# A change to a kernel

A Trainium2 kernel in raw Bass. Each change is traced through the code before it is run; then its result is given, and at the end why.

## The inputs

From the reference program:

~~~python
kernel_name = 'mk_recurrent_d1_jaxref_r8_2f67fb'
~~~

The reference program's inputs, by name, type and shape:

~~~text
L0_attn_x: float32 [4, 512, 128]
L0_attn_W_dkv: float32 [128, 32]
L0_attn_W_uk: float32 [32, 512]
L0_attn_W_uv: float32 [32, 512]
L0_attn_W_dq: float32 [128, 64]
L0_attn_W_uq: float32 [64, 512]
L0_attn_W_qr: float32 [64, 256]
L0_attn_W_kr: float32 [128, 32]
L0_attn_W_out: float32 [512, 128]
L0_attn_idx_wq: float32 [128, 256]
L0_attn_idx_wk: float32 [128, 64]
L0_attn_idx_w: float32 [4]
L0_attn_raw_delta: float32 [16]
L0_ffn_wqkv: float32 [2, 128, 1536]
L0_ffn_q_scale: float32 [2, 64]
L0_ffn_k_scale: float32 [2, 64]
L0_ffn_wo: float32 [2, 512, 128]
L0_ffn_ln_g: float32 [2, 128]
L0_ffn_ln_b: float32 [2, 128]
L0_ffn_w1: float32 [2, 128, 682]
L0_ffn_b1: float32 [2, 682]
L0_ffn_w2: float32 [2, 341, 128]
L0_ffn_b2: float32 [2, 128]
~~~

## The kernel

This version passes the check below. Parts that the changes do not touch are left out, as marked.

~~~python
from contextlib import ExitStack
import numpy as np
import concourse.bass as bass
from concourse import mybir
B, L, D = 4, 512, 128
P = 128
TILES = L // P
WIN = 64
NW_T = P // WIN
CKV, CQ, ROPE, HALF = 32, 64, 32, 16
HEADS, DH = 8, 64
IDX_HEADS = 4
TOPK = 96
FAR = TOPK - WIN
# ... lines 15 to 18 left out
PAIRS = HEADS // 2
SLOTS = 2 * WIN
SCALE = float((DH + ROPE) ** -0.5)
NEG = -1.0e30
RB = 8
GR = P // 32
class Columns:
    def __init__(self):
        self.at, self.n = {}, 0
    def add(self, name, width):
# ... lines 29 to 115 left out
class Region:
    def __init__(self, full):
        self.full, self.jobs, self.read = full, {}, None
    def start(self, pe, job, read, count):
        assert job not in self.jobs, job
        self.jobs[job] = len(self.jobs) + 1
# ... lines 122 to 125 left out
        self.jobs[job] = len(self.jobs) + 1
    def nth(self, job):
        return self.jobs[job]
class Signals:
    def __init__(self, sem):
# ... lines 131 to 171 left out
        self.keys_zeroed = sem("keys_zeroed")
        self.ckvs_ready = sem("ckvs_ready")
        self.qc_ready = sem("qc_ready")
# ... lines 175 to 179 left out
        self.qb_ready = sem("qb_ready")
# ... lines 181 to 188 left out
        self.idx_loaded0 = sem("idx_loaded0")
        self.idx_loaded1 = sem("idx_loaded1")
# ... lines 191 to 195 left out
        self.far_ready = sem("far_ready")
        self.vfar_ready = sem("vfar_ready")
        self.joined = sem("joined")
        self.jmax_ready = sem("jmax_ready")
        self.bias_ready = sem("bias_ready")
        self.jprob_ready = sem("jprob_ready")
        self.jrecip_ready = sem("jrecip_ready")
        self.jnormed = sem("jnormed")
        self.jpT_ready = sem("jpT_ready")
        self.blocks_ready = sem("blocks_ready")
        self.oT_ready = sem("oT_ready")
        self.fT_ready = sem("fT_ready")
        self.out_ready = sem("out_ready")
        self.out_stored = sem("out_stored")
        self.x_full = sem("x_full")
        self.y_full = sem("y_full")
        self.z_full = sem("z_full")
        self.w_full = sem("w_full")
        self.u_full = sem("u_full")
        self.regions = [self.x_full, self.y_full, self.z_full, self.w_full, self.u_full]
class Core:
    pass
def project(nc, b, k, scope):
    F, U32 = mybir.dt.float32, mybir.dt.uint32
    ALU, ACT, AX = mybir.AluOpType, mybir.ActivationFunctionType, mybir.AxisListType
    a, C, W = k.sems, k.C, k.W
    def sb(name, shape, dt=F):
        return k.sb(name, shape, dt, scope)
# ... lines 224 to 238 left out
    nmax, nbias = sb("nmax", [P, TILES, HEADS]), sb("nbias", [P, TILES, HEADS])
    rsum, rrec = sb("rsum", [P, TILES, HEADS]), sb("rrec", [P, TILES, HEADS])
# ... lines 241 to 245 left out
    rX, rY, rZ = Region(a.x_full), Region(a.y_full), Region(a.z_full)
    rW, rU = Region(a.w_full), Region(a.u_full)
# ... lines 248 to 254 left out
    def tile(i):
        return slice(i * P, (i + 1) * P)
    K, Q = 0, 1
    with nc.Block() as block:
        @block.tensor
        def _(pe):
            mm = nc.tensor.matmul
# ... lines 262 to 268 left out
            mm(k.Y[:, 0, :], W("idxk2"), k.xnT[:, WIN:], start=True, stop=True).then_inc(rY.full, 1)
# ... lines 270 to 272 left out
            last.then_inc(rX.full, 1)
# ... lines 274 to 302 left out
            def spread_k(l, c):
# ... lines 304 to 308 left out
                last.then_inc(rW.full, 1)
# ... lines 310 to 316 left out
            def scores(l, i):
                reg, r = pair(i)
                r.start(pe, f"s{l}.{i}", a.masked_ready, TILES * l + i + 1)
                for h in range(HEADS):
                    for w in range(NW_T):
                        t0 = i * P + w * WIN
# ... lines 323 to 331 left out
            def weigh_values(l, i):
# ... lines 333 to 339 left out
                last.then_inc(rW.full, 1)
            for l in range(LAYERS):
# ... lines 342 to 352 left out
                pe.wait_ge(a.k_ready, PAIRS * (l + 1))
# ... lines 354 to 372 left out
                mm(k.X[:, 0, :], C("mean_ones"), hT[:, WIN:], start=True, stop=True).then_inc(rX.full, 1)
                rY.start(pe, f"var{l}", a.lnh_ready, l + 1)
                pe.wait_ge(a.sqh_ready, l + 1)
                mm(k.Y[:, 0, :], C("mean_ones"), sq[:, 0, :], start=True, stop=True).then_inc(rY.full, 1)
# ... lines 377 to 414 left out
        def _(act):
# ... lines 416 to 451 left out
            def exps(l, i):
                act.wait_ge(a.nbias_ready, TILES * l + i + 1)
                for h in range(HEADS):
                    last = op(S[:, i, h, :], S[:, i, h, :], ACT.Exp, bias=nbias[:, i, h:h + 1],
                              scale=rnorm[:, Q, h // 2, i, h % 2:h % 2 + 1], accum_out=rsum[:, i, h:h + 1])
                last.then_inc(a.prob_ready, 1)
# ... lines 458 to 465 left out
            for l in range(LAYERS):
# ... lines 467 to 487 left out
                op(rn[:, :], lnr[:, :], ACT.Exp, scale=-0.5).then_inc(a.rstdh_ready, 1)
                act.wait_ge(a.hn_ready, l + 1)
                op(hng[:, :], hn[:, :], ACT.Identity, bias=W("lnb", l, 1), scale=W("lng", l, 1)).then_inc(a.hng_ready, 1)
                for j, (off, n) in enumerate(HCH):
                    reg, r = pair(j)
                    act.wait_ge(r.full, r.nth(f"up{l}.{j}"))
                    if j >= 2:
                        act.wait_ge(a.hid_ready, 3 * l + j - 1)
                    op(gl[0:n, j % 2, :], reg[0:n, 0, :], ACT.Gelu, bias=W("b1g", 3 * l + j, 1, rows=n)).then_inc(a.gelu_ready, 1)
# ... lines 497 to 499 left out
        def _(dve):
            ve = nc.vector
            step = [0]
            def link(ins):
                step[0] += 1
                ins.then_inc(a.dve_step, 1)
                dve.wait_ge(a.dve_step, step[0])
# ... lines 507 to 515 left out
            for i in range(TILES):
                ve.tensor_scalar(xn[:, i, :], k.x_in[:, i, :], mv[:, i, 0:1], rstd[:, i:i + 1], ALU.subtract,
                                 ALU.mult).then_inc(a.xn_ready, 1)
# ... lines 519 to 545 left out
            def shift_tokens(src, off):
                link(ve.tensor_copy(hT[0:64, WIN:], src[0:64, off:off + L]))
                ve.tensor_copy(hT[64:128, WIN:], src[64:128, off - 1:off - 1 + L]).then_inc(a.hT_ready, 1)
            def parts(l, n):
# ... lines 550 to 552 left out
                dve.wait_ge(r.full, r.nth(f"qk{l}.{n}"))
# ... lines 554 to 558 left out
                ve.scalar_tensor_tensor(pa[:, n % 2, :], reg[:, 0, :], W("qks", 4 * l + 2 * (1 - which), 1), C(cos),
                                        ALU.mult, ALU.mult).then_inc(a.parts_ready, 1)
            def inverse_norms(l, which):
# ... lines 562 to 564 left out
                if which == Q:
                    ve.reciprocal(r, r).then_inc(a.rn_ready, 1)
# ... lines 567 to 571 left out
            def norm_k(l, c):
                dve.wait_ge(a.ab_ready, 8 * l + c + 1)
                dve.wait_ge(rW.full, rW.nth(f"rk{l}.{c}"))
                link(ve.tensor_tensor(kZ[half(0), c, 0, WIN:], ab[half(0), c, :], k.Wb[half(0), :], ALU.mult))
                ve.tensor_tensor(kZ[half(1), c, 1, WIN:], ab[half(1), c, :], k.Wb[half(1), :], ALU.mult).then_inc(a.k_ready, 1)
            def mask_max(l, i):
                reg, r = pair(i)
                dve.wait_ge(r.full, r.nth(f"s{l}.{i}"))
                ve.tensor_tensor(S[:, i, :, :], reg.rearrange("p a (h s) -> p (a h) s", h=4),
                                 C("mask_f0" if i == 0 else "mask_f").unsqueeze(1).broadcast_to([P, HEADS, SLOTS]),
                                 ALU.add).then_inc(a.masked_ready, 1)
                dve.wait_ge(a.masked_ready, TILES * l + i + 1)
                ve.tensor_reduce(nmax[:, i, :], S[:, i, :, :], AX.X, ALU.max, negate=True).then_inc(a.max_ready, 1)
                dve.wait_ge(a.max_ready, TILES * l + i + 1)
                ve.tensor_tensor(nbias[:, i, :].rearrange("p (c e) -> p c e", e=2),
                                 nmax[:, i, :].rearrange("p (c e) -> p c e", e=2), rnorm[:, Q, :, i, :],
                                 ALU.mult).then_inc(a.nbias_ready, 1)
            def recips(l, i):
                dve.wait_ge(a.prob_ready, TILES * l + i + 1)
                ve.reciprocal(rrec[:, i, :], rsum[:, i, :]).then_inc(a.recip_ready, 1)
            def copy_o(l, i):
                dve.wait_ge(rW.full, rW.nth(f"o{l}.{i}"))
                ve.tensor_copy(oT[:, :, tile(i)], k.Wb.rearrange("p (c t) -> p c t", c=PAIRS)).then_inc(a.o_ready, 1)
            x, off = k.xnT, WIN
            dve.wait_ge(a.xnT_ready, 1)
            for l in range(LAYERS):
# ... lines 598 to 630 left out
                dve.wait_ge(rU.full, rU.nth(f"wo{l}"))
                ve.tensor_tensor(x1[:, 1:], k.Ub, x[:, off:off + L], ALU.add).then_inc(a.x1_ready, 1)
                dve.wait_ge(a.x1_ready, l + 1)
                shift_tokens(x1, 1)
                dve.wait_ge(rX.full, rX.nth(f"mean{l}"))
                ve.tensor_tensor(hc[:, :], hT[:, WIN:], k.X[:, 0, :], ALU.subtract).then_inc(a.hc_ready, 1)
# ... lines 637 to 639 left out
                ve.tensor_tensor(hn[:, :], hc[:, :], rn[:, :], ALU.mult).then_inc(a.hn_ready, 1)
                for j, (o, n) in enumerate(HCH):
                    reg, r = pair(j)
                    dve.wait_ge(r.full, r.nth(f"up{l}.{j}"))
                    dve.wait_ge(a.gelu_ready, 3 * l + j + 1)
                    ve.scalar_tensor_tensor(hid[0:n, j, :], reg[0:n, 1, :], W("b1a", 3 * l + j, 1, rows=n),
                                            gl[0:n, j % 2, :], ALU.add, ALU.mult).then_inc(a.hid_ready, 1)
                dve.wait_ge(rU.full, rU.nth(f"down{l}"))
                ve.scalar_tensor_tensor(x2[:, 1:], k.Ub, W("b2", l, 1), x1[:, 1:], ALU.add, ALU.add).then_inc(a.x2_ready, 1)
                dve.wait_ge(a.x2_ready, l + 1)
                x, off = x2, 1
def latents(nc, b, k, scope):
    F, BF = mybir.dt.float32, mybir.dt.bfloat16
    ALU, ACT = mybir.AluOpType, mybir.ActivationFunctionType
# ... lines 654 to 660 stand in the diff
    qa, krot = sb("qa", [P, 2, L]), sb("krot", [P, L])
    q3s = sb("q3s", [P, 2, 2, 3, L], BF)
    rest = sb("rest", [P, 2, FAR * 32])
    rX, rY, rZ, rW = Region(a.x_full), Region(a.y_full), Region(a.z_full), Region(a.w_full)
    rU = Region(a.u_full)
    SOFT = ("kr", "qr0", "qr1")
    def tile(i):
        return slice(i * P, (i + 1) * P)
    def soft_region(n):
        return (k.X, rX) if n % 2 == 0 else (k.Y, rY)
    def rank_region(j):
        return (k.Y, rY) if j % 2 == 0 else (k.X, rX)
    def xr_parts(j):
# ... lines 674 to 680 stand in the diff
        if s == 0:
            return rest[:, 0, 0:TILES * 32].rearrange("p (i d) -> p i d", d=32)
        if s <= TILES:
            return rest[:, s % 2, :].rearrange("p (r d) -> p r d", d=32)
        return rest[:, s % 2, 0:L]
    with nc.Block() as block:
        @block.tensor
        def _(pe):
            mm = nc.tensor.matmul
# ... lines 690 to 692 left out
            mm(k.X[:, 1, :], W("kr4p"), xnT, start=True, stop=True).then_inc(rX.full, 1)
            rZ.start(pe, "ckv", a.cq_ready, 1)
            mm(k.Z[0:CQ, 1, :], W("dq"), xnT, start=True, stop=True)
            mm(k.Z[:, 0, :], W("dkv4"), xnT, start=True, stop=True).then_inc(rZ.full, 1)
# ... lines 697 to 702 left out
            last.then_inc(rW.full, 1)
            pe.wait_ge(a.cq_ready, 1)
            for c in range(2):
# ... lines 706 to 708 left out
                mm(reg[:, 1, :], W("qrp", c * P, P, rows=CQ), cqT[:, :], start=True, stop=True).then_inc(r.full, 1)
            rU.start(pe, "qc0", a.qc_ready, 1)
            mm(k.Ub, k.m1[:, 0:P], cqT[:, :], start=True, stop=True).then_inc(rU.full, 1)
            rU.start(pe, "qc1", a.qc_ready, 2)
            mm(k.Ub, k.m1[:, P:2 * P], cqT[:, :], start=True, stop=True).then_inc(rU.full, 1)
            pe.wait_ge(a.soft_ready, 1)
            for j in range(TILES):
# ... lines 716 to 722 stand in the diff
        def _(act):
            op = nc.scalar.activation
            def softplus_log(n):
                reg, r = soft_region(n)
                act.wait_ge(r.full, r.nth(SOFT[n]))
# ... lines 728 to 731 left out
                op(mag[:, :, :], mag[:, :, :], ACT.Exp, scale=-1.0).then_inc(a.expn_ready, 1)
                act.wait_ge(a.expn_ready, n + 1)
                op(mag[:, :, :], mag[:, :, :], ACT.Ln, bias=1.0).then_inc(a.log_ready, 1)
            def hi(s):
                if s == 0:
                    act.wait_ge(a.ckvs_ready, 1)
                elif s <= TILES:
                    reg, r = rank_region(s - 1)
                    act.wait_ge(r.full, r.nth(f"xr{s - 1}"))
                elif s <= TILES + 2:
                    act.wait_ge(a.qc_ready, s - TILES)
                else:
                    act.wait_ge(a.qa_ready, s - TILES - 2)
                op(jobs[s][1][0], jobs[s][0], ACT.Copy).then_inc(a.hi_ready, 1)
            def mid(s):
                act.wait_ge(a.rest_ready, s + 1)
                op(jobs[s][1][1], rest_of(s), ACT.Copy).then_inc(a.mid_ready, 1)
# ... lines 749 to 763 stand in the diff
                mid(s - 1)
            mid(len(jobs) - 1)
        @block.gpsimd
        def _(pool):
            tt = nc.gpsimd.tensor_tensor
            for c in range(2):
                pool.wait_ge(a.soft_ready, c + 2)
# ... lines 771 to 777 stand in the diff
            ve = nc.vector
            step = [0]
            def link(ins):
                step[0] += 1
                ins.then_inc(a.l_step, 1)
                dve.wait_ge(a.l_step, step[0])
            def softplus(n):
                reg, r = soft_region(n)
                dve.wait_ge(a.log_ready, n + 1)
                ve.scalar_tensor_tensor(soft[:, n, :, :], reg, 0.0, mag[:, :, :], ALU.max,
                                        ALU.add).then_inc(a.soft_ready, 1)
                dve.wait_ge(a.soft_ready, n + 1)
            def rotate(dst, n, done):
                link(ve.tensor_tensor(prod[:, 0, :], soft[:, n, 0, :], C("tab_a_c"), ALU.mult))
                link(ve.tensor_tensor(prod[:, 1, :], soft[:, n, 1, :], C("tab_a_s"), ALU.mult))
                ve.tensor_tensor(dst, prod[:, 0, :], prod[:, 1, :], ALU.add).then_inc(done, 1)
            def take_hi(s):
                dve.wait_ge(a.hi_ready, s + 1)
                if s >= 2:
                    dve.wait_ge(a.lo_ready, s - 1)
                ve.tensor_tensor(rest_of(s), jobs[s][0], jobs[s][1][0], ALU.subtract).then_inc(a.rest_ready, 1)
# ... lines 799 to 812 stand in the diff
            rotate(qa[:, 0, :], 1, a.qa_ready)
            softplus(2)
            rotate(qa[:, 1, :], 2, a.qa_ready)
# ... lines 816 to 824 left out
        def _(sp):
            sp.wait_ge(a.lo_ready, len(jobs))
            for kind in range(2):
                for c in range(2):
                    sp.dma_start(k.q_scratch[kind, :, c * P:(c + 1) * P, :].rearrange("q p t -> p q t"),
                                 q3s[:, kind, c, :, :]).then_inc(a.q3_stored, 16)
            sp.wait_ge(a.q3_stored, 64)
def attend(nc, b, k, scope):
    F, BF, FH = mybir.dt.float32, mybir.dt.bfloat16, mybir.dt.float16
    ALU, ACT, AX = mybir.AluOpType, mybir.ActivationFunctionType, mybir.AxisListType
    a, C, W = k.sems, k.C, k.W
    def sb(name, shape, dt=F):
        return k.sb(name, shape, dt, scope)
    QTR = FAR // RB
    NF = TILES * QTR
# ... lines 840 to 853 stand in the diff
    fT, o_sb = sb("fT", [P, P]), sb("o_sb", [P, 2, D])
    rX, rY, rZ, rW = Region(a.x_full), Region(a.y_full), Region(a.z_full), Region(a.w_full)
    O2 = k.PS[:, 6:8, :]
    def tile(i):
        return slice(i * P, (i + 1) * P)
    def quad_region(o):
        return (k.Y, rY) if o % 2 == 0 else (k.Z, rZ)
    with nc.Block() as block:
        @block.tensor
        def _(pe):
            mm = nc.tensor.matmul
            def fetch(n):
                i, q = n // QTR, n % QTR
                pe.wait_ge(a.onehot_ready, n + 1)
                rZ.start(pe, f"gc{n}", a.kc_ready, n + 1)
                for e in range(2):
                    for j in range(i + 1):
                        last = mm(k.Z[0:96, e, :], k.CX[:, j, :], onehot[:, n % 2, j, e * 512:(e + 1) * 512],
                                  start=(j == 0), stop=(j == i))
                last.then_inc(rZ.full, 1)
                rY.start(pe, f"gr{n}", a.kr_far_ready, n + 1)
                for r in range(RB):
                    for j in range(i + 1):
                        last = mm(k.Y[0:96, r // 4, (r % 4) * P:(r % 4 + 1) * P], k.XR[:, j, q * RB + r, :],
                                  onehot[:, n % 2, j, r * P:(r + 1) * P], start=(j == 0), stop=(j == i))
                last.then_inc(rY.full, 1)
            def local_scores(i):
                rX.start(pe, f"ls{i}", a.lmasked, i + 1)
                for h in range(HEADS):
                    c, s0 = h // 4, (h % 4) * P
# ... lines 884 to 891 stand in the diff
                r.start(pe, f"fs{i}.{o}", a.far_ready, OCT * i + o + 1)
                if o == 0:
                    pe.wait_ge(a.kc_ready, QTR * (i + 1))
                    pe.wait_ge(a.kr_far_ready, QTR * (i + 1))
# ... lines 896 to 904 stand in the diff
                pe.wait_ge(a.jnormed, i + 1)
                for h in range(HEADS):
                    last = nc.tensor.transpose(k.X[:, h // 4, (h % 4) * P:(h % 4 + 1) * P], SC[:, i % 2, h, 0:SLOTS], C("ident"))
                last.then_inc(rX.full, 1)
            def weigh(i):
                rW.start(pe, f"pv{i}", a.oT_ready, i + 1)
                pe.wait_ge(a.jpT_ready, i + 1)
                pe.wait_ge(a.blocks_ready, i + 1)
                for e in range(2):
                    for w in range(NW_T):
                        mm(O2[0:CKV, e, :].rearrange("p (t g h) -> p t g h", g=GR, h=HEADS)[:, :, 2 * w:2 * w + 2, :],
                           k.ckvS[:, i, w, :],
# ... lines 917 to 923 stand in the diff
            def project_out(i):
                rX.start(pe, f"so{i}", a.fT_ready, i + 1)
                pe.wait_ge(a.oT_ready, i + 1)
                heads = OT[:, :, :].rearrange("p a (t g h) -> p h g (a t)", g=GR, h=HEADS)
                for h in range(HEADS):
# ... lines 929 to 953 stand in the diff
                                     k.q_scratch[kind, :, :, tile(i)].rearrange("q (c d) t -> d (q c) t", d=32)
                                     ).then_inc(a.q3_loaded, 16)
            def load_idx(n):
                i, q = n // QTR, n % QTR
                if n >= 2:
# ... lines 959 to 1014 stand in the diff
            loads = (a.idx_loaded0, a.idx_loaded1)
            step = [0]
            def link(ins):
                step[0] += 1
                ins.then_inc(a.d_step, 1)
                dve.wait_ge(a.d_step, step[0])
            def one_hots(n):
                i = n // QTR
                dve.wait_ge(loads[n % 2], 16 * (n // 2 + 1))
                for j in range(i + 1):
# ... lines 1025 to 1073 stand in the diff
                    dve.wait_ge(a.oT_ready, i)
                for g in range(GR):
# ... lines 1076 to 1087 stand in the diff
    cc, rr, ww, ss = layout()
    top = ExitStack()
    with top:
        def sb(name, shape, dt=F, ctx=top):
            return ctx.enter_context(nc.sbuf_tensor(name, shape, dt))
        def sem(name):
# ... lines 1094 to 1103 stand in the diff
        idx_h = sb("idx_h", [P, TILES, 32], FH)
        def C(name, rows=P):
            return consts[0:rows, cc.at[name][0]:cc.at[name][1]]
        def W(name, lo=0, width=None, r0=0, rows=P):
            s = ww.at[name][0] + lo
            return wts[r0:r0 + rows, s:(ww.at[name][1] if width is None else s + width)]
        PS = top.enter_context(nc.psum_tensor("PS", [P, 8, 512], F))
# ... lines 1111 to 1117 stand in the diff
            def S(name, lo, width):
                s = ss.at[name][0] + lo
                return setw[0:64, s:s + width]
            with nc.Block() as block:
                @block.sync
                def _(sp):
# ... lines 1124 to 1130 stand in the diff
                    for h in range(HEADS):
                        nc.tensor.matmul(PS[0:CQ, 0, h * CKV:(h + 1) * CKV], S("uqT", h * CQ, CQ),
                                         S("ukT", h * CKV, CKV), start=True, stop=True)
                        nc.tensor.matmul(PS[0:CKV, 2 + h // 4, (h % 4) * D:(h % 4 + 1) * D],
                                         S("uvT", h * CKV, CKV), S("out", h * D, D),
                                         start=True, stop=True).then_inc(setup_pe, 1)
                @block.scalar
                def _(act):
                    act.wait_ge(loaded, 64)
                    nc.scalar.activation(sig[:, 0:1], W("delta"), ACT.Sigmoid).then_inc(setup_act, 1)
                    act.wait_ge(setup_act, 1)
                    nc.scalar.activation(sig[:, 1:2], sig[:, 0:1], ACT.Sin, bias=C("negpi"),
                                         scale=float(2 * np.pi)).then_inc(setup_act, 1)
                    nc.scalar.activation(sig[:, 2:3], sig[:, 0:1], ACT.Sin, scale=float(np.pi)).then_inc(setup_act, 1)
                @block.vector
                def _(dve):
                    n = [0]
                    def link(ins):
                        n[0] += 1
                        ins.then_inc(setup_dve, 1)
                        dve.wait_ge(setup_dve, n[0])
                    dve.wait_ge(loaded, 64)
                    link(nc.vector.memset(xnT[:, 0:WIN], 0.0))
                    link(nc.vector.tensor_copy(istack[:, :], C("istack", 96)))
# ... lines 1155 to 1157 left out
                    link(nc.vector.tensor_tensor(sig[:, 5:6], sig[:, 1:2], C("sgn"), ALU.mult))
                    link(nc.vector.tensor_scalar(sig[:, 6:7], sig[:, 5:6], -1.0, None, ALU.mult))
                    cosd, sins, neg_sins = sig[:, 4:5], sig[:, 5:6], sig[:, 6:7]
                    for tab in ("tab_a", "tab_b"):
                        tc, ts = C(tab + "_c"), C(tab + "_s")
                        link(nc.vector.tensor_scalar(tmp_t[:, :], tc, sins, None, ALU.mult))
# ... lines 1164 to 1175 stand in the diff
        k.x_in, k.xnT, k.gate, k.idx_h, k.istack, k.m1, k.mo, k.rot_tab = x_in, xnT, gate, idx_h, istack, m1, mo, rot_tab
        k.x_d, k.out_d, k.scratch, k.q_scratch = x_d, out_d, scratch, q_scratch
        every = []
        def loop_sem(name):
# ... lines 1180 to 1185 left out
                nc.gpsimd.sem_clear(s)
            nc.all_engine_barrier()
        with nc.Fori(0, B) as b:
            with ExitStack() as scope:
# ... lines 1190 to 1197 stand in the diff
                    latents(nc, b, k, scope)
                clear_regions()
                with ExitStack() as scope:
                    attend(nc, b, k, scope)
# ... lines 1202 to 1205 left out
def kernel(**inputs):
# ... lines 1207 to 1212 left out
    consts, rots = constants()
    def rows(m, n=P):
# ... lines 1215 to 1258 left out
~~~

## The check

Each version is built for the chip and then run in the instruction-level simulator with its race detector on. The run must end, and the outputs must be finite and agree with the reference within bounds. A version can fail by a data race, a semaphore race, a deadlock, NaN or inf, wrong values, a read of memory that it has not written, or a refusal by the build. The simulator fills memory that was never written with NaN and refuses most reads of bytes that still belong to an earlier tile. The race detector takes semaphore waits and drains, with what follows from them, as order. Queue order serves between TensorE's matmuls and transposes, except in the row-tile case below; on another engine it does not order a compute instruction's write after an earlier compute instruction's read, whatever the distance. It also counts as data races, when nothing orders them, two engines on one PSUM bank and 32-partition quadrant, reads included; two matmuls from different row tiles of one tiling mode into one bank and quadrant; and two Pool instructions in which different Q7 cores both read or both write the same 16 partitions, the cores being counted from each operand's start partition. A wait on an engine's compute instruction covers its earlier compute instructions. Most reads of SBUF or PSUM bytes last written under another tensor's name are refused, padding included.

## Change 1, to the kernel above

~~~diff
--- before.py
+++ after.py
@@ -654,7 +654,7 @@
     a, C, W = k.sems, k.C, k.W
     def sb(name, shape, dt=F):
         return k.sb(name, shape, dt, scope)
-    cqT = sb("cqT", [CQ, L])
+    cqT, qcT = sb("cqT", [CQ, L]), sb("qcT", [P, 2, L])
     mag, soft = sb("mag", [P, 2, L]), sb("soft", [P, 3, 2, L])
     prod = sb("prod", [P, 2, L])
     pprod = sb("pprod", [P, 2, L])
@@ -674,7 +674,7 @@
         return [k.XR[:, j, :, 32 * q:32 * q + 32] for q in range(3)]
     jobs = [(k.ckvS[:, :, 1, :], [k.CX[:, :, 32 * q:32 * q + 32] for q in range(3)], "r i d")]
     jobs += [(rank_region(j)[0].rearrange("p a (r d) -> p (a r) d", d=32), xr_parts(j), None) for j in range(TILES)]
-    jobs += [(k.qcT[:, c, :], [q3s[:, 0, c, q, :] for q in range(3)], None) for c in range(2)]
+    jobs += [(qcT[:, c, :], [q3s[:, 0, c, q, :] for q in range(3)], None) for c in range(2)]
     jobs += [(qa[:, c, :], [q3s[:, 1, c, q, :] for q in range(3)], None) for c in range(2)]
     def rest_of(s):
         src = jobs[s][0]
@@ -716,7 +716,7 @@
                 reg, r = rank_region(j)
                 r.start(pe, f"xr{j}", a.rest_ready, j + 2)
                 for e in range(2):
-                    last = mm(reg[:, e, :], soft[0:32, 0, 0, tile(j)], k.rot_tab[:, e * 512:(e + 1) * 512],
+                    last = mm(reg[:, e, :], soft[32:64, 0, 0, tile(j)], k.rot_tab[:, e * 512:(e + 1) * 512],
                               start=True, stop=True)
                 last.then_inc(r.full, 1)
         @block.scalar
@@ -749,15 +749,17 @@
             softplus_log(0)
             act.wait_ge(rZ.full, rZ.nth("ckv"))
             act.wait_ge(a.keys_zeroed, 1)
-            for g in range(GR):
-                rows = slice(32 * g, 32 * g + 32)
-                op(k.key_c[rows, g, WIN:], k.Z[rows, 0, :], ACT.Copy)
+            for e in range(2):
+                rows = slice(32 * e, 32 * e + 32)
+                op(k.key[rows, e, WIN:], k.Z[rows, 0, :], ACT.Copy)
             op(cqT[:, :], k.Z[0:CQ, 1, :], ACT.Copy).then_inc(a.cq_ready, 1)
             softplus_log(1)
             softplus_log(2)
             for c in range(2):
                 act.wait_ge(rU.full, rU.nth(f"qc{c}"))
-                op(k.qcT[:, c, :], k.Ub, ACT.Copy).then_inc(a.qc_ready, 1)
+                for e in range(2):
+                    op(k.q_loc[0:64, 2 * c + e, :], k.PS[64 * e:64 * e + 64, 7, :], ACT.Copy)
+                op(qcT[:, c, :], k.Ub, ACT.Copy).then_inc(a.qc_ready, 1)
             hi(0)
             for s in range(1, len(jobs)):
                 hi(s)
@@ -771,7 +773,10 @@
                 tt(pprod[:, 0, :], soft[:, c + 1, 0, :], C("tab_b_c"), ALU.mult).then_inc(a.pool_prod, 1)
                 tt(pprod[:, 1, :], soft[:, c + 1, 1, :], C("tab_b_s"), ALU.mult).then_inc(a.pool_prod, 1)
                 pool.wait_ge(a.pool_prod, 2 * c + 2)
-                tt(k.qrB[:, c, :], pprod[:, 0, :], pprod[:, 1, :], ALU.add).then_inc(a.qb_ready, 1)
+                for e in range(2):
+                    rows = slice(64 * e, 64 * e + 64)
+                    last = tt(k.q_loc[64:128, 2 * c + e, :], pprod[rows, 0, :], pprod[rows, 1, :], ALU.add)
+                last.then_inc(a.qb_ready, 1)
                 pool.wait_ge(a.qb_ready, c + 1)
         @block.vector
         def _(dve):
@@ -799,14 +804,14 @@
             def lo(s):
                 dve.wait_ge(a.mid_ready, s + 1)
                 ve.tensor_tensor(jobs[s][1][2], rest_of(s), jobs[s][1][1], ALU.subtract).then_inc(a.lo_ready, 1)
-            link(ve.memset(k.key_r[:, :, :], 0.0))
-            ve.memset(k.key_c[:, :, :], 0.0).then_inc(a.keys_zeroed, 1)
+            ve.memset(k.key[:, :, :], 0.0).then_inc(a.keys_zeroed, 1)
+            dve.wait_ge(a.keys_zeroed, 1)
             softplus(0)
             rotate(krot[:, :], 0, a.krT_ready)
             dve.wait_ge(a.krT_ready, 1)
-            for g in range(GR):
-                rows = slice(32 * g, 32 * g + 32)
-                link(ve.tensor_copy(k.key_r[rows, g, WIN:], krot[rows, :]))
+            for e in range(2):
+                rows = slice(64 + 32 * e, 64 + 32 * e + 32)
+                link(ve.tensor_copy(k.key[rows, e, WIN:], krot[rows, :]))
             dve.wait_ge(rW.full, rW.nth("ckvs"))
             ve.tensor_copy(k.ckvS[:, :, :, :], k.Wb[:, 0:TILES * NW_T * 32].rearrange("p (i w d) -> p i w d", w=NW_T, d=32)).then_inc(a.ckvs_ready, 1)
             softplus(1)
@@ -840,14 +845,14 @@
     OCT = 4
     idxb = sb("idxb", [P, 2, RB * P], FH)
     onehot = sb("onehot", [P, 2, TILES, RB * P], BF)
-    KC, KR = sb("KC", [96, 32, P], BF), sb("KR", [96, 32, P], BF)
+    KC, KR = sb("KC", [96, 2, 32, P], BF), sb("KR", [96, 2, 32, P], BF)
     q3 = sb("q3", [96, 2, 24, P], BF)
-    V = sb("V", [P, 32, CKV])
+    V = sb("V", [P, 2, 32, CKV])
     J = SLOTS + FAR
     SC = sb("SC", [P, 2, HEADS, J])
     SN = sb("SN", [P, HEADS, 32])
-    nmax, bias = sb("jmax", [P, HEADS]), sb("jbias", [P, HEADS])
-    rsum, rrec = sb("jsum", [P, HEADS]), sb("jrec", [P, HEADS])
+    nmax, bias = sb("jmax", [P, 2, HEADS]), sb("jbias", [P, 2, HEADS])
+    rsum, rrec = sb("jsum", [P, 2, HEADS]), sb("jrec", [P, 2, HEADS])
     PT, PN = sb("PT", [P, HEADS, P]), sb("PN", [P, HEADS, 32])
     PB = sb("PB", [P, 32, GR, HEADS])
     OT = sb("OT", [CKV, 2, 512])
@@ -884,8 +889,7 @@
                     for w in range(NW_T):
                         t0 = i * P + w * WIN
                         out = k.X[64 * w:64 * w + 64, c, s0:s0 + P]
-                        mm(out, k.qcT[:, c, t0:t0 + WIN], k.key_c[:, h % 4, t0:t0 + SLOTS], start=True, stop=False)
-                        last = mm(out, k.qrB[:, c, t0:t0 + WIN], k.key_r[:, h % 4, t0:t0 + SLOTS], start=False, stop=True)
+                        last = mm(out, k.q_loc[:, h // 2, t0:t0 + WIN], k.key[:, h % 2, t0:t0 + SLOTS], start=True, stop=True)
                 last.then_inc(rX.full, 1)
             def far_scores(i, o):
                 reg, r = quad_region(o)
@@ -896,9 +900,9 @@
                     pe.wait_ge(a.q3_loaded, 96 * (i + 1))
                 for q in range(8):
                     t, out = 8 * o + q, reg[:, q // 4, (q % 4) * P:(q % 4 + 1) * P]
-                    mm(out[:, 96:P], KC[:, t, :], k.istack[:, :], start=True, stop=True)
-                    mm(out[:, 0:96], KC[:, t, :], q3[:, 0, :, t::32], start=True, stop=False)
-                    last = mm(out[:, 0:96], KR[:, t, :], q3[:, 1, :, t::32], start=False, stop=True)
+                    mm(out[:, 96:P], KC[:, i % 2, t, :], k.istack[:, :], start=True, stop=True)
+                    mm(out[:, 0:96], KC[:, i % 2, t, :], q3[:, 0, :, t::32], start=True, stop=False)
+                    last = mm(out[:, 0:96], KR[:, i % 2, t, :], q3[:, 1, :, t::32], start=False, stop=True)
                 last.then_inc(r.full, 1)
             def probs_T(i):
                 rX.start(pe, f"lt{i}", a.jpT_ready, i + 1)
@@ -917,7 +921,7 @@
                            PT[:, :, :].rearrange("p h (g t) -> p t g h", g=GR)[:, 16 * e:16 * e + 16, 2 * w:2 * w + 2, :],
                            start=(w == 0), stop=False, skip_group_check=True)
                     for t in range(16 * e, 16 * e + 16):
-                        last = mm(O2[0:CKV, e, (t % 16) * 32:(t % 16 + 1) * 32], V[:, t, :],
+                        last = mm(O2[0:CKV, e, (t % 16) * 32:(t % 16 + 1) * 32], V[:, i % 2, t, :],
                                   PB[:, t, :, :].rearrange("p g h -> p (g h)"), start=False, stop=True,
                                   skip_group_check=True)
                 last.then_inc(rW.full, 1)
@@ -929,25 +933,47 @@
                     last = mm(k.X[:, 0, 0:P], k.mo[:, h * D:(h + 1) * D], heads[:, h, :, :],
                               start=(h == 0), stop=(h == HEADS - 1))
                 last.then_inc(rX.full, 1)
+            def turn_back(i):
                 rX.start(pe, f"fin{i}", a.out_ready, i + 1)
                 pe.wait_ge(a.fT_ready, i + 1)
                 nc.tensor.transpose(k.X[:, 1, 0:P], fT[:, :], C("ident")).then_inc(rX.full, 1)
             for n in range(QTR):
                 fetch(n)
+            local_scores(0)
             for i in range(TILES):
-                local_scores(i)
-                for o in range(OCT):
-                    far_scores(i, o)
+                nxt = QTR * (i + 1)
+                far_scores(i, 0)
                 if i + 1 < TILES:
-                    for n in range(QTR * (i + 1), QTR * (i + 2)):
-                        fetch(n)
-                probs_T(i)
-                weigh(i)
-                project_out(i)
+                    fetch(nxt)
+                far_scores(i, 1)
+                if i + 1 < TILES:
+                    fetch(nxt + 1)
+                if i:
+                    probs_T(i - 1)
+                far_scores(i, 2)
+                if i + 1 < TILES:
+                    fetch(nxt + 2)
+                if i:
+                    weigh(i - 1)
+                far_scores(i, 3)
+                if i:
+                    project_out(i - 1)
+                if i + 1 < TILES:
+                    fetch(nxt + 3)
+                if i:
+                    turn_back(i - 1)
+                if i + 1 < TILES:
+                    local_scores(i + 1)
+            probs_T(TILES - 1)
+            weigh(TILES - 1)
+            project_out(TILES - 1)
+            turn_back(TILES - 1)
         @block.sync
         def _(sp):
             loads = (a.idx_loaded0, a.idx_loaded1)
             def load_q3(i):
+                if i:
+                    sp.wait_ge(a.far_ready, OCT * i)
                 for kind in range(2):
                     for part in range(3):
                         sp.dma_start(q3[32 * part:32 * part + 32, kind, :, :],
@@ -959,56 +985,70 @@
                     sp.wait_ge(a.onehot_ready, n - 1)
                 sp.dma_start(idxb[:, n % 2, :].rearrange("p (r t) -> p r t", r=RB),
                              k.scratch[q * RB:(q + 1) * RB, tile(i)].partition_broadcast(P)).then_inc(loads[n % 2], 16)
+            def store(i):
+                sp.wait_ge(a.out_ready, i + 1)
+                sp.dma_start(k.out_d[bass.ds(b, 1), tile(i), :].rearrange("a p d -> (a p) d"), o_sb[:, i % 2, :]).then_inc(a.out_stored, 16)
             load_idx(0)
             load_idx(1)
             load_q3(0)
             for n in range(2, QTR + 2):
                 load_idx(n)
             for i in range(TILES):
+                for n in range(QTR * (i + 1) + 2, min(QTR * (i + 2) + 2, NF)):
+                    load_idx(n)
                 if i + 1 < TILES:
-                    sp.wait_ge(a.far_ready, OCT * (i + 1))
                     load_q3(i + 1)
-                    for n in range(QTR * (i + 1) + 2, min(QTR * (i + 2) + 2, NF)):
-                        load_idx(n)
-                sp.wait_ge(a.out_ready, i + 1)
-                sp.dma_start(k.out_d[bass.ds(b, 1), tile(i), :].rearrange("a p d -> (a p) d"), o_sb[:, i % 2, :]).then_inc(a.out_stored, 16)
+                if i:
+                    store(i - 1)
+            store(TILES - 1)
             sp.wait_ge(a.out_stored, 16 * TILES)
         @block.gpsimd
         def _(pool):
             for i in range(TILES):
                 pool.wait_ge(a.jrecip_ready, i + 1)
                 nc.gpsimd.tensor_tensor(SC[:, i % 2, :, :], SC[:, i % 2, :, :],
-                                        rrec[:, :].unsqueeze(2).broadcast_to([P, HEADS, J]), ALU.mult).then_inc(a.jnormed, 1)
+                                        rrec[:, i % 2, :].unsqueeze(2).broadcast_to([P, HEADS, J]), ALU.mult).then_inc(a.jnormed, 1)
         @block.scalar
         def _(act):
             op = nc.scalar.activation
             def keep_content(n):
-                q = n % QTR
+                i, q = n // QTR, n % QTR
                 act.wait_ge(rZ.full, rZ.nth(f"gc{n}"))
-                op(KC[:, :, :].rearrange("p t (g r) -> p r g t", g=GR)[:, q * RB:(q + 1) * RB, :, :],
+                op(KC[:, i % 2, :, :].rearrange("p t (g r) -> p r g t", g=GR)[:, q * RB:(q + 1) * RB, :, :],
                    k.Z[0:96, :, :].rearrange("p a (r g t) -> p (a r) g t", g=GR, t=32), ACT.Copy).then_inc(a.kc_ready, 1)
+            def keep_values(i, o):
+                reg, r = quad_region(o)
+                act.wait_ge(r.full, r.nth(f"fs{i}.{o}"))
+                if o == 0 and i >= 2:
+                    act.wait_ge(rW.full, rW.nth(f"pv{i - 2}"))
+                op(V[:, i % 2, 8 * o:8 * o + 8, :], reg.rearrange("p a (q c) -> p (a q) c", c=P)[:, :, 96:P],
+                   ACT.Copy).then_inc(a.vfar_ready, 1)
+            def exps(i):
+                act.wait_ge(a.bias_ready, i + 1)
+                for h in range(HEADS):
+                    last = op(SC[:, i % 2, h, :], SC[:, i % 2, h, :], ACT.Exp, bias=bias[:, i % 2, h:h + 1], scale=SCALE,
+                              accum_out=rsum[:, i % 2, h:h + 1])
+                last.then_inc(a.jprob_ready, 1)
+            def copy_PT(i):
+                act.wait_ge(rX.full, rX.nth(f"lt{i}"))
+                op(PT[:, :, :], k.X.rearrange("p a (h t) -> p (a h) t", h=4), ACT.Copy).then_inc(a.jpT_ready, 1)
+            def copy_OT(i):
+                act.wait_ge(rW.full, rW.nth(f"pv{i}"))
+                op(OT[:, :, :], O2[0:CKV, :, :], ACT.Copy).then_inc(a.oT_ready, 1)
             for n in range(QTR):
                 keep_content(n)
             for i in range(TILES):
                 for o in range(OCT):
-                    reg, r = quad_region(o)
-                    act.wait_ge(r.full, r.nth(f"fs{i}.{o}"))
-                    if o == 0 and i:
-                        act.wait_ge(a.oT_ready, i)
-                    op(V[:, 8 * o:8 * o + 8, :], reg.rearrange("p a (q c) -> p (a q) c", c=P)[:, :, 96:P],
-                       ACT.Copy).then_inc(a.vfar_ready, 1)
-                act.wait_ge(a.bias_ready, i + 1)
-                for h in range(HEADS):
-                    last = op(SC[:, i % 2, h, :], SC[:, i % 2, h, :], ACT.Exp, bias=bias[:, h:h + 1], scale=SCALE,
-                              accum_out=rsum[:, h:h + 1])
-                last.then_inc(a.jprob_ready, 1)
-                if i + 1 < TILES:
-                    for n in range(QTR * (i + 1), QTR * (i + 2)):
-                        keep_content(n)
-                act.wait_ge(rX.full, rX.nth(f"lt{i}"))
-                op(PT[:, :, :], k.X.rearrange("p a (h t) -> p (a h) t", h=4), ACT.Copy).then_inc(a.jpT_ready, 1)
-                act.wait_ge(rW.full, rW.nth(f"pv{i}"))
-                op(OT[:, :, :], O2[0:CKV, :, :], ACT.Copy).then_inc(a.oT_ready, 1)
+                    keep_values(i, o)
+                    if i + 1 < TILES:
+                        keep_content(QTR * (i + 1) + o)
+                    if i and o == 1:
+                        copy_PT(i - 1)
+                    if i and o == 2:
+                        copy_OT(i - 1)
+                exps(i)
+            copy_PT(TILES - 1)
+            copy_OT(TILES - 1)
         @block.vector
         def _(dve):
             ve = nc.vector
@@ -1025,49 +1065,37 @@
                     last = ve.tensor_scalar(onehot[:, n % 2, j, :], idxb[:, n % 2, :], C("iota")[:, j:j + 1], None, ALU.is_equal)
                 last.then_inc(a.onehot_ready, 1)
             def keep_rope(n):
-                q = n % QTR
+                i, q = n // QTR, n % QTR
                 dve.wait_ge(rY.full, rY.nth(f"gr{n}"))
-                ve.tensor_copy(KR[:, :, :].rearrange("p t (g r) -> p r g t", g=GR)[:, q * RB:(q + 1) * RB, :, :],
+                ve.tensor_copy(KR[:, i % 2, :, :].rearrange("p t (g r) -> p r g t", g=GR)[:, q * RB:(q + 1) * RB, :, :],
                                k.Y[0:96, :, :].rearrange("p a (r g t) -> p (a r) g t", g=GR, t=32)).then_inc(a.kr_far_ready, 1)
-            link(ve.memset(PB[:, :, :, :], 0.0))
-            one_hots(0)
-            one_hots(1)
-            for n in range(QTR):
-                keep_rope(n)
-                one_hots(n + 2)
-            for i in range(TILES):
+            def mask_local(i):
                 dve.wait_ge(rX.full, rX.nth(f"ls{i}"))
                 ve.tensor_tensor(SC[:, i % 2, :, 0:SLOTS], k.X.rearrange("p a (h s) -> p (a h) s", h=4),
                                  C("mask_a0" if i == 0 else "mask_a").unsqueeze(1).broadcast_to([P, HEADS, SLOTS]),
                                  ALU.add).then_inc(a.lmasked, 1)
-                for o in range(OCT):
-                    reg, r = quad_region(o)
-                    dve.wait_ge(r.full, r.nth(f"fs{i}.{o}"))
-                    dve.wait_ge(a.vfar_ready, OCT * i + o + 1)
-                    for g in range(GR):
-                        part = reg[32 * g:32 * g + 32, :, :].rearrange("p a (q c) -> p (a q) c", c=P)[:, :, 0:96]
-                        part = part.rearrange("p q (k h g) -> p q h k g", k=3, g=GR)[:, :, :, :, g]
-                        last = ve.tensor_reduce(SN[32 * g:32 * g + 32, :, 8 * o:8 * o + 8].rearrange("p h t -> p t h"),
-                                                part, AX.X, ALU.add)
-                    last.then_inc(a.far_ready, 1)
+            def take_scores(i, o):
+                reg, r = quad_region(o)
+                dve.wait_ge(r.full, r.nth(f"fs{i}.{o}"))
+                dve.wait_ge(a.vfar_ready, OCT * i + o + 1)
+                for g in range(GR):
+                    part = reg[32 * g:32 * g + 32, :, :].rearrange("p a (q c) -> p (a q) c", c=P)[:, :, 0:96]
+                    part = part.rearrange("p q (k h g) -> p q h k g", k=3, g=GR)[:, :, :, :, g]
+                    last = ve.tensor_reduce(SN[32 * g:32 * g + 32, :, 8 * o:8 * o + 8].rearrange("p h t -> p t h"),
+                                            part, AX.X, ALU.add)
+                last.then_inc(a.far_ready, 1)
+            def join_max(i):
                 dve.wait_ge(a.far_ready, OCT * (i + 1))
                 ve.transpose(SC[:, i % 2, :, SLOTS:J], SN[:, :, :]).then_inc(a.joined, 1)
                 dve.wait_ge(a.joined, i + 1)
                 dve.wait_ge(a.lmasked, i + 1)
-                ve.tensor_reduce(nmax[:, :], SC[:, i % 2, :, :], AX.X, ALU.max, negate=True).then_inc(a.jmax_ready, 1)
+                ve.tensor_reduce(nmax[:, i % 2, :], SC[:, i % 2, :, :], AX.X, ALU.max, negate=True).then_inc(a.jmax_ready, 1)
                 dve.wait_ge(a.jmax_ready, i + 1)
-                ve.tensor_scalar(bias[:, :], nmax[:, :], SCALE, None, ALU.mult).then_inc(a.bias_ready, 1)
-                nxt = range(QTR * (i + 1), QTR * (i + 2)) if i + 1 < TILES else []
-                for m, n in enumerate(nxt):
-                    keep_rope(n)
-                    if n + 2 < NF:
-                        one_hots(n + 2)
-                    if m == 0:
-                        dve.wait_ge(a.jprob_ready, i + 1)
-                        ve.reciprocal(rrec[:, :], rsum[:, :]).then_inc(a.jrecip_ready, 1)
-                if not nxt:
-                    dve.wait_ge(a.jprob_ready, i + 1)
-                    ve.reciprocal(rrec[:, :], rsum[:, :]).then_inc(a.jrecip_ready, 1)
+                ve.tensor_scalar(bias[:, i % 2, :], nmax[:, i % 2, :], SCALE, None, ALU.mult).then_inc(a.bias_ready, 1)
+            def recips(i):
+                dve.wait_ge(a.jprob_ready, i + 1)
+                ve.reciprocal(rrec[:, i % 2, :], rsum[:, i % 2, :]).then_inc(a.jrecip_ready, 1)
+            def spread_blocks(i):
                 dve.wait_ge(a.jnormed, i + 1)
                 link(ve.transpose(PN[:, :, :], SC[:, i % 2, :, SLOTS:J]))
                 if i:
@@ -1076,12 +1104,44 @@
                     e = slice(32 * g, 32 * g + 32)
                     last = ve.tensor_copy(PB[e, :, g, :], PN[e, :, :].rearrange("p h t -> p t h"))
                 last.then_inc(a.blocks_ready, 1)
+            def gate_out(i):
                 dve.wait_ge(rX.full, rX.nth(f"so{i}"))
                 ve.tensor_tensor(fT[:, :], k.X[:, 0, 0:P], k.gate[:, tile(i)], ALU.mult).then_inc(a.fT_ready, 1)
+            def add_residual(i):
                 dve.wait_ge(rX.full, rX.nth(f"fin{i}"))
                 if i >= 2:
                     dve.wait_ge(a.out_stored, 16 * (i - 1))
                 ve.tensor_tensor(o_sb[:, i % 2, :], k.X[:, 1, 0:P], k.x_in[:, i, :], ALU.add).then_inc(a.out_ready, 1)
+            link(ve.memset(PB[:, :, :, :], 0.0))
+            one_hots(0)
+            one_hots(1)
+            for n in range(QTR):
+                keep_rope(n)
+                one_hots(n + 2)
+            mask_local(0)
+            for i in range(TILES):
+                for o in range(OCT):
+                    take_scores(i, o)
+                    if i and o == 3:
+                        gate_out(i - 1)
+                    n = QTR * (i + 1) + o
+                    if n < NF:
+                        keep_rope(n)
+                    if n + 2 < NF:
+                        one_hots(n + 2)
+                    if i and o == 0:
+                        recips(i - 1)
+                    if i and o == 1:
+                        spread_blocks(i - 1)
+                join_max(i)
+                if i:
+                    add_residual(i - 1)
+                if i + 1 < TILES:
+                    mask_local(i + 1)
+            recips(TILES - 1)
+            spread_blocks(TILES - 1)
+            gate_out(TILES - 1)
+            add_residual(TILES - 1)
 def build(nc, x_d, const_d, rot_d, weights_d, setup_d, scratch, q_scratch, out_d):
     F, BF, FH, U32 = mybir.dt.float32, mybir.dt.bfloat16, mybir.dt.float16, mybir.dt.uint32
     ALU, ACT, AX = mybir.AluOpType, mybir.ActivationFunctionType, mybir.AxisListType
@@ -1094,10 +1154,11 @@
             return top.enter_context(nc.semaphore(name))
         consts = sb("consts", [P, cc.n])
         wts = sb("wts", [P, ww.n])
-        rot_tab = sb("rot_tab", [32, FAR * 32])
         istack = sb("istack_bf", [96, 32], BF)
         m1 = sb("m1", [CQ, HEADS * CKV])
-        mo = sb("mo", [CKV, HEADS * D])
+        mo_rot = sb("mo_rot", [2 * CKV, HEADS * D])
+        mo = mo_rot[0:CKV, :]
+        rot_tab = mo_rot[CKV:2 * CKV, :]
         x_in = sb("x_in", [P, TILES, D])
         xnT = sb("xnT", [P, WIN + L])
         gate = sb("gate", [P, L])
@@ -1111,7 +1172,7 @@
         X, Y, Z, Wb, Ub = PS[:, 0:2, :], PS[:, 2:4, :], PS[:, 4:6, :], PS[:, 6, :], PS[:, 7, :]
         loaded, setup_pe, setup_act, setup_dve = (sem(n) for n in ("loaded", "setup_pe", "setup_act", "setup_dve"))
         with ExitStack() as scope:
-            rots = sb("rots", [32, rr.n], F, scope)
+            rots = sb("rots", [2 * CKV, rr.n], F, scope)
             setw = sb("setw", [64, ss.n], F, scope)
             sig = sb("sig", [P, 8], F, scope)
             tmp_t = sb("tmp_t", [P, L], F, scope)
@@ -1124,7 +1185,7 @@
                     sp.dma_start(consts[:, :], const_d).then_inc(loaded, 16)
                     sp.dma_start(wts[:, :], weights_d).then_inc(loaded, 16)
                     sp.dma_start(setw[:, :], setup_d).then_inc(loaded, 16)
-                    sp.dma_start(rots[:, :], rot_d).then_inc(loaded, 16)
+                    sp.dma_start(rots[CKV:, :], rot_d).then_inc(loaded, 16)
                 @block.tensor
                 def _(pe):
                     pe.wait_ge(loaded, 64)
@@ -1164,12 +1225,12 @@
                         link(nc.vector.tensor_scalar(tc, tc, cosd, None, ALU.mult))
                         link(nc.vector.scalar_tensor_tensor(tc, ts, neg_sins, tc, ALU.mult, ALU.add))
                         link(nc.vector.scalar_tensor_tensor(ts, ts, cosd, tmp_t[:, :], ALU.mult, ALU.add))
-                    link(nc.vector.tensor_scalar(rot_tab[:, :], rots[:, 0:FAR * 32], sig[0:32, 4:5], None, ALU.mult))
-                    link(nc.vector.scalar_tensor_tensor(rot_tab[:, :], rots[:, FAR * 32:], sig[0:32, 1:2],
-                                                        rot_tab[:, :], ALU.mult, ALU.add))
+                    link(nc.vector.tensor_scalar(rot_tab, rots[CKV:, 0:FAR * 32], sig[32:64, 4:5], None, ALU.mult))
+                    link(nc.vector.scalar_tensor_tensor(rot_tab, rots[CKV:, FAR * 32:], sig[32:64, 1:2],
+                                                        rot_tab, ALU.mult, ALU.add))
                     dve.wait_ge(setup_pe, HEADS)
                     link(nc.vector.tensor_copy(m1[:, :], PS[0:CQ, 0, 0:HEADS * CKV]))
-                    link(nc.vector.tensor_copy(mo[:, :], PS[0:CKV, 2:4, :].rearrange("p a b -> p (a b)")))
+                    link(nc.vector.tensor_copy(mo, PS[0:CKV, 2:4, :].rearrange("p a b -> p (a b)")))
         nc.all_engine_barrier()
         k = Core()
         k.sb, k.C, k.W, k.PS, k.X, k.Y, k.Z, k.Wb, k.Ub = sb, C, W, PS, X, Y, Z, Wb, Ub
@@ -1190,8 +1251,7 @@
                 project(nc, b, k, scope)
             clear_regions()
             with ExitStack() as kept:
-                k.key_c, k.key_r = sb("key_c", [P, GR, WIN + L], F, kept), sb("key_r", [P, GR, WIN + L], F, kept)
-                k.qcT, k.qrB = sb("qcT", [P, 2, L], F, kept), sb("qrB", [P, 2, L], F, kept)
+                k.q_loc, k.key = sb("q_loc", [P, PAIRS, L], F, kept), sb("key", [P, 2, WIN + L], F, kept)
                 k.CX, k.ckvS = sb("CX", [P, TILES, 96], BF, kept), sb("ckvS", [P, TILES, NW_T, CKV], F, kept)
                 k.XR = sb("XR", [P, TILES, FAR, 96], BF, kept)
                 with ExitStack() as scope:
~~~

### Trace

1. The hunks in order.
 - latents: `qcT` becomes a local `[P, 2, L]`, and `jobs` reads it.
 - xr matmuls: lhsT moves to `soft[32:64]`, and `k.rot_tab` moves to partitions 32:64.
 - ScalarE: content keys go to `k.key[rows, e, WIN:]`, e<2. `k.q_loc[0:64, 2c+e]` comes from bank 7.
 - Pool: writes `k.q_loc[64:128, 2c+e]`.
 - DVE: one memset of `k.key`, rope rows at 64+32e.
 - attend: KC, KR, V, jmax, jbias, jsum, jrec get two slots. Local scores become one K=128 matmul. PE, SP, ScalarE and DVE loops are skewed by one tile.
 - build: `mo_rot [64, 1024]` holds mo and rot_tab; `rots` has 64 partitions, loaded at 32:64.
 - kept scope: q_loc and key replace four tensors.

2. Local score algebra. Head 5: `h // 2`=2, `h % 2`=1. Pair 2 = 2c+e with c=1, e=0, so q_loc rows 0:64 come from rows 0:64 of qc1, heads 4 and 5; head 5 sits in rows 32:64. `key[:, 1]` has content in rows 32:64 and rope in 96:128; the rest is the memset's zero. Pool puts pprod rows 0:64 into rows 64:128, so head 5's rope is at 96:128. It matches. Columns: t0 reaches 448, plus 128 is 576, the width of `key`.

3. Initialisation of those. q_loc: pairs 0..3 for c, e in {0,1}, rows 0:64 by ScalarE and 64:128 by Pool, every byte. ScalarE waits `keys_zeroed` 1 before its key copies, DVE waits it too, and the partitions differ (0:64 against 64:128). The qcT copy increments `qc_ready` last, so a wait on it covers the two q_loc reads of bank 7, and qc1's start needs `qc_ready` 1.

4. Pool shift. Can two cores meet on 16 partitions? Counted from operand starts, e=0 reads 0:64 and e=1 reads 64:128, disjoint. Both write 64:128 from the same start, so the same core per group. `pool.wait_ge(a.pool_prod, 2 * c + 2)` separates the producers, and `pool.wait_ge(a.qb_ready, c + 1)` separates the next pass. Both inputs share one start. The Trainium skill does not say that a Pool output must start where its inputs do.

5. rot_tab at 32. lhsT `soft[32:64]` and rhs `rot_tab` both start at 32, a legal row tile. Are the values the same? krot's four 32-row groups already served as copies of one key, so kr4 and kr4p replicate. `sig[32:64]` must equal `sig[0:32]`: tab_a takes `cosd` over all 128 rows for krot, whose four groups have to hold one rotated key, so the angles repeat per 32. `rots[CKV:]` is loaded, and the two DVE operations read only those rows with inputs and scalars at start 32. xr writes banks of X and Y only after the region's reader wait, and the other printed K=32 matmuls are in the attend block. The row-tile question closes with `r.start(...)`.

6. Space in attend. KC and KR +16384, V +4096, statistics +128. Kept: 26624 becomes 12800, so −13824; rot_tab −4096. Net about +2.7 KB. Printed attend, kept and top tensors come to about 151 KB, plus consts and wts, whose widths are left out; growth is small.

7. PE order against X. Jobs: ls0, ls1, lt0, so0, fin0, ls2, lt1, so1, fin1, ls3, lt2, so2, fin2, lt3, so3, fin3. lt0 needs `lmasked` 2: DVE's `mask_local(1)` ends trip 0. ls2 needs `out_ready` 1: `add_residual(0)` comes in DVE trip 1 before `mask_local(2)`, after fin0, which PE issues before ls2. lt3 needs `out_ready` 3, from DVE trip 3. No cycle.

8. PE against Y and Z, trip i=1. Y: fs0, gr8, gr9, fs2, gr10, gr11. Z: gc8, fs1, gc9, gc10, fs3, gc11.
 - gr8 needs `far_ready` 5, DVE take(1,0), which needs ScalarE's keep_values(1,0); ahead of that sits exps(0), needing `bias_ready` 1 from DVE join_max(0), end of trip 0.
 - fs1 needs kc 9: ScalarE runs kv0, kc8. fs2 needs kr 10: DVE keep_rope(9) at o=1, before spread.
 - probs_T(0) needs `jnormed` 1: DVE recips(0) at o=0, then Pool.
 - weigh(0) needs `blocks_ready` 1 (DVE o=1) and `jpT_ready` 1 (ScalarE o=1).
 - project_out(0) needs `oT_ready` 1: ScalarE copy_OT(0) at o=2 after kc10, and PE issues gc10 before weigh(0). fetch(11) follows; DVE's gate_out(0) waits so0, issued before gr11.
 Progress on every queue.

9. Last trips. i=2: keep_rope 12..15, one_hots 14, 15. i=3: n=16 fails `n < NF`, and PE has no fetches; tail recips(3), Pool, spread_blocks(3), probs_T(3), weigh(3), copy_OT(3), gate_out(3), add_residual(3) runs forward. ScalarE ends with exps(3), copy_PT(3), copy_OT(3), as needed.

10. SP. Loads 0..5 up front, then 6..9, q3(1), 10..13, q3(2), store(0), 14, 15, q3(3), store(1), store(2), store(3). Load 14 sits behind store(0), which needs `out_ready` 1 (end of DVE trip 1); one_hots(14) is in DVE trip 2 at o=0. q3(3) needs `far_ready` 12, end of trip 2's takes, and load 15 precedes it. add_residual(3) needs `out_stored` 32, i.e. store(1), issued before. Load n waits `onehot_ready` n−1, so the idxb slot is free. q3(i) waits `far_ready` 4i, so the tile's readers are finished.

11. `out_stored`: can add_residual(2)'s wait for 16 be met by stores 0 and 1 mixed? The Trainium skill warns of exactly this for two DMAs on one semaphore. Both versions issue store(1) after `out_ready` 2 with no wait on store(0), and the wait value is unchanged, so the change adds no new overlap at this pair; store(2) still cannot be issued before the wait. A small residual doubt stays, since queue order is no completion order.

12. Reused slots.
 - KC/KR slot (i+1)%2: keep_content waits gc of the next tile, issued after far_scores(i−1); PE order covers the reads.
 - V: `act.wait_ge(rW.full, rW.nth(f"pv{i - 2}"))`.
 - SC slot (i+1)%2, written by mask_local(i+1): ls(i+1) follows probs_T(i−1), which waited `jnormed`; DVE's own transpose read is linked.
 - PT: copy_PT(i) follows the pv(i−1) wait. OT: pv(i) follows project_out(i−1) on PE.
 - PB: `oT_ready` i. PN: gate_out(i−1) waited so(i−1), behind weigh(i−1), behind `blocks_ready` i.
 - fT: add_residual(i−1) waited fin(i−1). SN: the `joined` wait.
 - jmax and jbias: recips(i−2) waited exps(i−2). jsum: exps(i) waits `bias_ready`, after recips(i−2). jrec: spread_blocks(i−2) waited Pool.

13. Bank conflicts. fin writes bank 1 of X only after `fT_ready`, so gate_out's read of bank 0 is over. take_scores waits `vfar_ready`, keeping ScalarE and DVE apart on Y and Z. O2 is restarted after `oT_ready`. Onehot slots: keep_rope(n) waits gr{n}, behind gc{n}, just before one_hots(n+2).

14. Weighing. No fault was met. The riskiest new access is mask_local(i+1) rewriting the SC slot of tile i−1 under the skewed schedule, closed by `dve.wait_ge(rX.full, rX.nth(f"ls{i}"))` with PE's order behind probs_T and its `jnormed` wait. The remaining doubts are the Pool partition shift and the unseen widths. The forecast is a pass.

Verdict before the run: it passes the check (chance of passing: 86 in 100).

### Result

The version failed with a semaphore race.

~~~text
SemaphoreRace: DVE (I-3565) waits for semaphore $182 out_stored >= 32, which can be met by SP (I-3141) (incremented it to 32) and also by SP (I-3147) (incremented it to 48): on hardware the wait may pass after either.
~~~

## Trying a fix

DVE's wait for `out_stored` >= 32 is the one in `add_residual(3)`, 16 * (3 - 1), which guards `o_sb` slot 1. SP I-3141 is `store(1)`, raising the count to 32; I-3147 is `store(2)`, raising it to 48. `store(2)` waits only for `out_ready` 3, given by `add_residual(2)`, which counted 16. So it is ordered neither after the wait for 32 nor after `store(1)` landed. Step 11 examined only the wait for 16. The change set this off by moving loads 14 and 15 and `load_q3(3)` ahead of `store(1)`; before, they lay between stores 1 and 2, and likely supplied the order. A repair must order each store after the previous one's completion. A wait inside `store` does so for every pair and keeps the skewed loops.

~~~diff
--- before.py
+++ after.py
@@ -987,4 +987,6 @@
                              k.scratch[q * RB:(q + 1) * RB, tile(i)].partition_broadcast(P)).then_inc(loads[n % 2], 16)
             def store(i):
+                if i:
+                    sp.wait_ge(a.out_stored, 16 * i)
                 sp.wait_ge(a.out_ready, i + 1)
                 sp.dma_start(k.out_d[bass.ds(b, 1), tile(i), :].rearrange("a p d -> (a p) d"), o_sb[:, i % 2, :]).then_inc(a.out_stored, 16)
~~~

SP now issues `store(2)` only after the count reached 32, so its increment follows those that DVE's wait counts; stores 1 and 3 follow 16 and 48 likewise. Each added wait needs only a store already issued, so no cycle arises, and the final 64 is unchanged. The reported wait is near the end of the attend block, so most of the new schedule had already run; a fault in left-out lines or later batches remains possible. Chance of passing: 88 in 100.

The patched version passed the check.

The pass confirms that ordering each store behind the previous completion removes the race; the patched version was not run on a chip. It cures the fault and keeps the skewed loops, giving up any overlap between stores. The sentence that a repair must order each store after the previous one's completion is too strict: only `store(2)` had to follow `store(1)`. DVE's waits for loads 14 and 15 already put `store(1)` behind `store(0)`, and no DVE wait needs `store(3)` behind 48. Two semaphores by slot, as `loads` has, would also name the store. That loads 14 and 15 had supplied the order was not tested alone.

## Why change 1 failed

For a wait for at least a count, a later increment is safe if it is ordered after the wait or after the increments that the wait counted. The Trainium skill's DMA page says that two in-flight DMAs sharing a semaphore can satisfy a wait early, and reports stale data from it.

What likely protected the old kernel is a chain through the loads. `one_hots(14)` and `one_hots(15)` waited for loads issued behind `store(1)` and came before `add_residual(2)`, which releases `store(2)`. The skill's page has a DMA's semaphore write land after every earlier write of the same engine.

A chip could overwrite slot 1 while `store(1)` still reads it; the long gap between `store(1)` and `store(2)` should make this rare here (not run).

The trace in hindsight. Step 11 stopped short. It named the right semaphore and the right page, then tested only the wait for 16: "store(2) still cannot be issued before the wait". For the wait of 16 the store to clear was `store(1)`; there loads 14 and 15 still lie between stores 0 and 1, and DVE waits for both before `add_residual(1)` releases `store(1)`. The wait of 32 had lost that cover. Step 10 passed over it with "add_residual(3) needs `out_stored` 32, i.e. store(1)", equating a count with a particular DMA.

Step 11 held "adds no new overlap at this pair" to stores 0 and 1, where it is true, and did not compare what SP issues between stores 1 and 2. Step 10's own list ends in "store(1), store(2), store(3)", with no load between them. Step 14 then dropped the doubt from its list altogether. The patched version supplies the missing order on SP itself. The space sum of step 6 recounts to 2688 bytes and stands.

To carry over. When a pipeline is skewed around DMAs that share one completion semaphore, take every counted wait, the last included, and ask whether a later DMA can already be issued when it is reached. If so, and nothing orders that DMA after the completions counted, the count does not name the DMA whose buffer is reused.
